# A change to a kernel

A Trainium2 kernel in raw Bass. Each change is traced through the code before it is run; then its result is given, and at the end why.

## The inputs

From the reference program:

~~~python
kernel_name = 'mk_recurrent_d2_jaxref_r8_d0f701'
~~~

The reference program's inputs, by name, type and shape:

~~~text
L0_attn_q: float32 [2, 1024, 256]
L0_attn_Wq: float32 [256, 2048]
L0_attn_bq: float32 [2048]
L0_attn_Wk: float32 [256, 128]
L0_attn_bk: float32 [128]
L0_attn_Wv: float32 [256, 128]
L0_attn_bv: float32 [128]
L0_attn_Wo: float32 [2048, 256]
L0_attn_bo: float32 [256]
L0_ffn_router_weight: float32 [64, 256]
L0_ffn_e_bias: float32 [64]
L0_ffn_w_gate: float32 [64, 256, 88]
L0_ffn_w_up: float32 [64, 256, 88]
L0_ffn_w_down: float32 [64, 88, 256]
L0_ffn_sh_gate: float32 [256, 88]
L0_ffn_sh_up: float32 [256, 88]
L0_ffn_sh_down: float32 [88, 256]
L1_attn_weight_qkv: float32 [384, 256]
L1_attn_weight_proj: float32 [256, 256]
L1_ffn_w_fc: float32 [1024, 256]
L1_ffn_w_proj: float32 [256, 1024]
~~~

## The kernel

This version passes the check below. Parts that the changes do not touch are left out, as marked.

~~~python
from contextlib import ExitStack
import concourse.bass as bass
from concourse import mybir
F32 = mybir.dt.float32
F16 = mybir.dt.float16
I32 = mybir.dt.int32
ACT = mybir.ActivationFunctionType
ALU = mybir.AluOpType
AX = mybir.AxisListType
P = 128
BATCH, SEQ, D = 2, 1024, 256
NTOK = BATCH * SEQ
NT = NTOK // P
KH = D // P
HQ, DH = 16, 128
NE, FF, TOPK, GROUPS, TOPG = 64, 88, 8, 8, 4
PER_G = NE // GROUPS
CAP = 128
ROUTE_SCALE = 2.5
NH1, NKV1, HD1 = 16, 4, 16
REP1 = NH1 // NKV1
GS1 = (REP1 + 2) * HD1
QKV1 = NKV1 * GS1
FF1 = 4 * D
QB = 128.0
EPS_LN, EPS_Q = 1e-5, 1e-6
SA, SB = 8, 16
GE = 16
NGE = NE // GE
BIG, SENTINEL = 3.0e38, -3.0e38
SKIP = 1.0e6
XR = 7
WG = 2
WR = 3
YS = 4
EARLY = 2
LATE = 4
STEPS = 4
BESIDE = (NT - EARLY - LATE) * STEPS
POOL_T0 = 10
SUM_AT, TERN_AT = 16, (22, 30, 38, 46)
SC = 4
NP = NT // 2
GT = 2
PREP = 11
ORDER = [p + NP * i for p in range(NP) for i in range(2)]
def beside(n):
    done, now = n * BESIDE // NE, (n + 1) * BESIDE // NE
    return (EARLY + done // STEPS, done % STEPS) if now > done else None
GATE_AT = (4, 6, 8)
MOMENTS_AT = 15
LATE_STEPS = [(i, step) for i in range(NT - LATE, NT) for step in range(STEPS)]
NEWTON, ROW_STEPS = 11, 8
RSQRT_SEED = 1597463007.0
WSCALE = 256.0
def build(nc, q, Wk, bk, Wv, bv, Wo, bo, rw, eb, wg, wu, wd, sg, su, sd, wqkv, wpo, wfc, wpj, out):
    x_v = q.rearrange("b (t p) d -> p (b t) d", p=P)
    out_v = out.rearrange("b (t p) d -> p (b t) d", p=P)
    tok_d = nc.dram_tensor("tok_d", (NTOK + P, D + NE), F32, kind="Internal").ap()
    acc_d = [nc.dram_tensor(f"acc_d{i}", (NTOK + P, D), F32, kind="Internal").ap() for i in range(2)]
    slot_d = nc.dram_tensor("slot_d", (NE * CAP,), F32, kind="Internal").ap()
    tok_v = tok_d.rearrange("(t p) d -> p t d", p=P)
    acc_v = [a.rearrange("(t p) d -> p t d", p=P) for a in acc_d]
    with ExitStack() as ctx:
        def sb(name, shape, dt=F32):
            return ctx.enter_context(nc.sbuf_tensor(name, shape, dt))
        def sem(name):
            return ctx.enter_context(nc.semaphore(name))
        two = [ctx.enter_context(nc.psum_tensor(f"two{i}", [P, 1024], F32)) for i in range(4)]
        def bk_(i):
            return two[i // 2][:, (i % 2) * 512:(i % 2) * 512 + 512]
        x = sb("x", [P, NT, D])
        xn = sb("xn", [P, NT, D])
        kT = sb("kT", [P, NTOK])
        vT = sb("vT", [P, NTOK])
        v = sb("v", [P, NT, DH])
        wfcT = sb("wfcT", [P, KH, FF1], F16)
        wpjT = sb("wpjT", [P, FF1 // P, D], F16)
        wqT_hi = sb("wqT_hi", [P, KH, QKV1], F16)
        wqT_lo = sb("wqT_lo", [P, KH, QKV1], F16)
        wpoT = sb("wpoT", [P, KH, D])
        WoS = sb("WoS", [P, D])
        rwT = sb("rwT", [P, KH, NE])
        sgu = sb("sgu", [P, 2, KH, FF])
        sdn = sb("sdn", [FF, D])
        bkc = sb("bkc", [P, 1])
        bks = sb("bks", [P, 1])
        bvc = sb("bvc", [P, 1])
        bo_b = sb("bo_b", [P, D])
        eb_b = sb("eb_b", [P, NE])
        ident = sb("ident", [P, P])
        ident16 = sb("ident16", [P, P], F16)
        ones = sb("ones", [P, P])
        ones16 = sb("ones16", [P, P], F16)
        before16 = sb("before16", [P, P], F16)
        tid_i = sb("tid_i", [P, NT], I32)
        tid = sb("tid", [P, NT])
        trash_i = sb("trash_i", [P, 1], I32)
        trash = sb("trash", [P, 1])
        diag = sb("diag", [P, GE])
        st = sb("st", [P, NT, 6])
        mv = sb("mv", [P, NT, 2])
        rstd = sb("rstd", [P, NT])
        gsum = sb("gsum", [P, 2])
        gwv = sb("gwv", [P, 2])
        thr = sb("thr", [P, 2])
        nthr = sb("nthr", [P, 2])
        gsp = sb("gsp", [P, NT, 12])
        gr = sb("gr", [P, NT, 12])
        mx8 = sb("mx8", [P, NT, 8])
        rep8 = sb("rep8", [P, NT, 8])
        gmask = sb("gmask", [P, NT, GROUPS])
        den = sb("den", [P, NT])
        rden = sb("rden", [P, NT])
        empty = sb("empty", [P, NE])
        slotR = sb("slotR", [P, NGE * SB])
        slotE = sb("slotE", [NE, CAP])
        idxE = sb("idxE", [P, NE], I32)
        nmax = sb("nmax", [P, NT])
        rsum = sb("rsum", [P, NT])
        rinv = sb("rinv", [P, NT])
        A = sb("A", [P, 8192])
        xT = A[:, 0:4096].rearrange("p (t k n) -> p t k n", t=NT, k=KH)
        Wo_s = A[:, 4096:8192].rearrange("p (h n) -> p h n", h=HQ)
        sh_t, sh_a = A[0:FF, 6144:6656], A[0:FF, 6656:7168]
        sh_h = [A[0:FF, 7168 + 512 * i:7680 + 512 * i] for i in range(2)]
        probs = [A[:, 1024 * i:1024 * i + 1024] for i in range(2)]
        probT = [A[:, 2048 + 1024 * i:3072 + 1024 * i].rearrange("p (i j) -> p i j", i=8) for i in range(2)]
        s0 = A[:, 4096:8192].rearrange("p (t d) -> p t d", t=NT)
        F = sb("F", [P, 15104])
        def f_te(i):
            return F[:, 1024 * i:1024 * i + 1024].rearrange("p (t e) -> p t e", t=NT)
        s_sig, s_sc, s_masked, s_rep, s_sel, s_w = f_te(0), f_te(1), f_te(4), f_te(5), f_te(6), f_te(7)
        t_hi1 = F[:, 2048:2560].rearrange("p (g j) -> p g j", j=4)
        t_lo1 = F[:, 2560:3072].rearrange("p (g j) -> p g j", j=4)
        t_hi2, t_m2, t_l2, t_lo2 = [F[:, 3072 + 256 * i:3328 + 256 * i].rearrange("p (g j) -> p g j", j=2)
                                    for i in range(4)]
        t_hi3, t_m3, t_l3, t_lo3 = [F[:, 4096 + 128 * i:4224 + 128 * i].rearrange("p (g j) -> p g j", j=1)
                                    for i in range(4)]
        pos_i, b_i, a_i = f_te(2).bitcast(I32), f_te(3).bitcast(I32), f_te(4).bitcast(I32)
        rw_s = F[0:NE, 5120:5120 + D]
        Wk_s, Wv_s = [F[:, 6144 + 256 * i:6400 + 256 * i].rearrange("p (k n) -> p k n", k=KH) for i in range(2)]
        H = F[:, 8192:10752].bitcast(F16)
        sel16 = H[:, 0:1024].rearrange("p (e t) -> p e t", t=NT)
        cum16 = H[:, 1024:2048].rearrange("p (e t) -> p e t", t=NT)
        keep16 = H[:, 2048:3072].rearrange("p (e t) -> p e t", t=NT)
        a16 = H[:, 3072:4096].rearrange("p (t e) -> p t e", t=NT)
        b16 = H[:, 4096:5120].rearrange("p (t e) -> p t e", t=NT)
        slot_m = F[:, 0:1024].rearrange("p (g e) -> p g e", e=GE)
        hot_a = F[:, 10752:14848].bitcast(F16).rearrange("p (t e a) -> p t e a", t=NT, a=SA)
        wfc_s = F[:, 0:2048].rearrange("p (c d) -> p c d", c=FF1 // P)
        wpj_s = F[:, 2048:4096].rearrange("p (c d) -> p c d", c=KH)
        wqkv_s = F[:, 4096:4864].rearrange("p (c d) -> p c d", c=QKV1 // P)
        wpo_s = F[:, 4864:5376].rearrange("p (c d) -> p c d", c=KH)
        tern_tmp = F[:, 8704:10752]
        acc1 = F[:, 10752:14848].rearrange("p (t d) -> p t d", t=NT)
        oT = [F[:, 14848 + 128 * i:14976 + 128 * i] for i in range(2)]
        at = [0]
        def l1(n):
            at[0] += n
            assert at[0] <= 10752, at
            return F[:, at[0] - n:at[0]]
        hiT = [l1(512).bitcast(F16) for _ in range(2)]
        loT = [l1(512).bitcast(F16) for _ in range(2)]
        hi16 = [l1(512).bitcast(F16) for _ in range(GT)]
        lo16 = [l1(512).bitcast(F16) for _ in range(GT)]
        xq = [l1(GT * D).rearrange("p (q d) -> p q d", q=GT) for _ in range(2)]
        qT_hi = l1(GT * D // 2).bitcast(F16).rearrange("p (q k n) -> p q k n", q=GT, k=KH)
        qT_lo = l1(GT * D // 2).bitcast(F16).rearrange("p (q k n) -> p q k n", q=GT, k=KH)
        s1 = [l1(GT * D).rearrange("p (q d) -> p q d", q=GT) for _ in range(2)]
        qkv1 = [l1(QKV1).rearrange("p (g c) -> p g c", c=GS1) for _ in range(2)]
        kv0 = [l1(NKV1 * 2 * HD1).rearrange("p (g c) -> p g c", c=2 * HD1) for _ in range(2)]
        pr = l1(D).rearrange("p (g r d) -> p g r d", r=REP1, d=HD1)
        dk, dv, hv, mid = [l1(NKV1 * HD1).rearrange("p (g d) -> p g d", d=HD1) for _ in range(4)]
        att = l1(GT * D).rearrange("p (s n) -> p s n", s=2)
        tg = [l1(GT * D).rearrange("p (s d) -> p s d", s=2) for _ in range(2)]
        tz = l1(GT * D).rearrange("p (q d) -> p q d", q=GT)
        zu = l1(GT * D).rearrange("p (q d) -> p q d", q=GT)
        W = sb("W", [P, 8192])
        hot_b = W[:, :].bitcast(F16).rearrange("p (b t e) -> p b t e", b=SB, t=NT)
        wgu = [W[:, 704 * r:704 * r + 704].rearrange("p (e m k f) -> p e m k f", e=WG, m=2, k=KH) for r in range(WR)]
        wdn = [W[0:FF, 2112 + 512 * r:2624 + 512 * r].rearrange("p (e n) -> p e n", e=WG) for r in range(WR)]
        xg = [W[:, 3648 + 320 * r:3968 + 320 * r] for r in range(XR)]
        xgT = [W[:, 5888 + 256 * r:6144 + 256 * r].rearrange("p (k n) -> p k n", k=KH) for r in range(2)]
        hT = [W[0:FF, 6400 + 128 * r:6528 + 128 * r] for r in range(2)]
        eth = [W[:, 6656 + 128 * r:6656 + 128 * r + FF] for r in range(2)]
        h = [W[:, 6912 + 128 * r:6912 + 128 * r + FF] for r in range(2)]
        gu = [bk_(6 + r)[:, 0:2 * FF] for r in range(2)]
        hT_bank = [bk_(6 + r)[0:FF, 256:256 + CAP] for r in range(2)]
        ysb = [W[:, 7168 + 256 * r:7424 + 256 * r] for r in range(YS)]
        hid = [W[:, 2048 * i:2048 * i + 2048].rearrange("p (q f) -> p q f", q=GT) for i in range(2)]
        sq = [W[:, 4096 + FF1 * i:4096 + FF1 * i + FF1] for i in range(GT)]
        attT = W[:, 6144:6144 + GT * D].rearrange("p (s k n) -> p s k n", s=2, k=KH)
        st1 = sb("st1", [P, GT, 6])
        mv1 = sb("mv1", [P, GT, 2])
        amax, qscale, hsum, nmean, ssq, hscale, hbias, tmpc = [
            sb(n, [P, GT]) for n in ("amax", "qscale", "hsum", "nmean", "ssq", "hscale", "hbias", "tmpc")]
        kvscale, fcscale, zhalf = [[sb(f"{n}{i}", [P, GT]) for i in range(2)] for n in ("kvscale", "fcscale", "zhalf")]
        gwc = sb("gwc", [P, 2])
        nv, ny, nt2 = [sb(n, [P, 4 * GT]) for n in ("nv", "ny", "nt2")]
        ni = sb("ni", [P, 4 * GT], I32)
        dif, td = [sb(n, [P, NH1]) for n in ("dif", "td")]
        ld_x = [sem(f"ld_x{c}") for c in range(4)]
        ld_w0 = sem("ld_w0")
        ld_w1 = sem("ld_w1")
        ld_wo = sem("ld_wo")
        ld_w2 = sem("ld_w2")
        ld_sh = sem("ld_sh")
        ld_e = [sem(f"ld_e{r}") for r in range(WR)]
        consts = sem("consts")
        pool_seq = sem("pool_seq")
        wos_done = sem("wos_done")
        dve = sem("dve_seq")
        act = sem("act_seq")
        ln1_var, ln1_std, xn_ready, xn_stored, w_ready, w_stored = [sem(n) for n in (
            "ln1_var", "ln1_std", "xn_ready", "xn_stored", "w_ready", "w_stored")]
        rwT_ps, rwT_ready, xT_ps, xT_ready, logits_ps, tanh_ready, bks_ready = [sem(n) for n in (
            "rwT_ps", "rwT_ready", "xT_ps", "xT_ready", "logits_ps", "tanh_ready", "bks_ready")]
        kv_ps, kv_ready, vt_ps, v_ready, gsum_ready, gw_ps, gw_ready, tern_ready, prep_ps, prep_ready, prep_lo = [sem(n) for n in (
            "kv_ps", "kv_ready", "vt_ps", "v_ready", "gsum_ready", "gw_ps", "gw_ready", "tern_ready", "prep_ps", "prep_ready", "prep_lo")]
        sel_ready, pos_ps, hot_a_ready, tid_ready, hot_ready, slot_ps, slotR_ready, slot_out, slot_in, idx_ps, idxE_ready = [
            sem(n) for n in ("sel_ready", "pos_ps", "hot_a_ready", "tid_ready", "hot_ready", "slot_ps", "slotR_ready", "slot_out", "slot_in",
                             "idx_ps", "idxE_ready")]
        sgu_ps, stanh_ready, shT_ready, sdn_ps, sy_ready, acc_init = [sem(n) for n in (
            "sgu_ps", "stanh_ready", "shT_ready", "sdn_ps", "sy_ready", "acc_init")]
        xg_ld = [sem(f"xg_ld{r}") for r in range(XR)]
        xgT_ps, xgT_ready, gu_ps, gtanh_ready, h_ready, hT_ps, hT_ready, y_ps, y_ready = [sem(n) for n in (
            "xgT_ps", "xgT_ready", "gu_ps", "gtanh_ready", "h_ready", "hT_ps", "hT_ready", "y_ps", "y_ready")]
        y_added = [sem(f"y_added{i}") for i in range(2)]
        acc_ld = [sem(f"acc_ld{i}") for i in range(NP)]
        sc_ps, nmax_ready, probs_ready, pT_ps, pT_act, pT_dve, o_ps, oT_ready, wo_ps, s0_ready = [sem(n) for n in (
            "sc_ps", "nmax_ready", "probs_ready", "pT_ps", "pT_act", "pT_dve", "o_ps", "oT_ready", "wo_ps", "s0_ready")]
        acc_ready, gate_ready, silu_ready, x1_ready, xq_ready, qT_ps, qT_hi_ready, qT_lo_ready = [sem(n) for n in (
            "acc_ready", "gate_ready", "silu_ready", "x1_ready", "xq_ready", "qT_ps", "qT_hi_ready", "qT_lo_ready")]
        scale_ready, qkv_ps, qkv_ready, prod_ready, dif_ready, td_ready, att0_ready, att_ready, attT_ps, attT_ready, s1_ps, s1_ready = [
            sem(n) for n in ("scale_ready", "qkv_ps", "qkv_ready", "prod_ready", "dif_ready", "td_ready", "att0_ready",
                             "att_ready", "attT_ps",
                             "attT_ready", "s1_ps", "s1_ready")]
        fc_ps, gelu_ready, nmean_ready, sq_ready, zhalf_ready, hi_ready, lo_ready, hT1_ps, hT1_ready = [
            sem(n) for n in ("fc_ps", "gelu_ready", "nmean_ready", "sq_ready", "zhalf_ready",
                             "hi_ready", "lo_ready", "hT1_ps", "hT1_ready")]
        z_ps, ztanh_ready, zu_ready, out_ready, out_stored = [sem(n) for n in (
            "z_ps", "ztanh_ready", "zu_ready", "out_ready", "out_stored")]
        def pair(a, p):
            return a.rearrange("p (s i) d -> p s i d", s=2)[:, :, p, :]
        def heads(a):
            return a.unsqueeze(2).to_broadcast([P, NKV1, REP1, HD1])
        att_h = [att[:, s_, :].rearrange("p (g r d) -> p g r d", r=REP1, d=HD1) for s_ in range(2)]
        block = ctx.enter_context(nc.Block())
        @block.sync
        def _(sp):
            for c in range(4):
                sp.dma_start(x[:, 4 * c:4 * c + 4, :], x_v[:, 4 * c:4 * c + 4, :]).then_inc(ld_x[c], 16)
            sp.dma_start(rw_s, rw).then_inc(ld_w0, 16)
            sp.dma_start(eb_b[:, :], eb.rearrange("(a n) -> a n", a=1).to_broadcast([P, NE])).then_inc(ld_w0, 16)
            for dst, src in ((Wk_s, Wk), (Wv_s, Wv)):
                sp.dma_start(dst[:, :, :], src.rearrange("(p k) n -> p k n", k=KH)).then_inc(ld_w0, 16)
            for dst, src in ((bkc, bk), (bvc, bv)):
                sp.dma_start(dst[:, :], src.rearrange("(p a) -> p a", a=1)).then_inc(ld_w0, 16)
            sp.dma_start(Wo_s, Wo.rearrange("(h p) n -> p h n", p=P)).then_inc(ld_wo, 16)
            for m, src in enumerate((sg, su)):
                sp.dma_start(sgu[:, m, :, :], src.rearrange("(p k) f -> p k f", k=KH)).then_inc(ld_sh, 16)
            sp.dma_start(sdn[:, :], sd).then_inc(ld_sh, 16)
            sp.dma_start(bo_b[:, :], bo.rearrange("(a n) -> a n", a=1).to_broadcast([P, D])).then_inc(ld_sh, 16)
            for c in range(4):
                sp.wait_ge(xn_ready, 4 * c + 4)
                sp.dma_start(tok_v[:, 4 * c:4 * c + 4, 0:D], xn[:, 4 * c:4 * c + 4, :]).then_inc(xn_stored, 16)
            sp.wait_ge(xn_ready, NT)
            sp.dma_start(tok_d[NTOK:NTOK + P, 0:D], xn[:, 0, :]).then_inc(xn_stored, 16)
            sp.wait_ge(w_ready, 1)
            sp.dma_start(tok_v[:, 0:NT, D:D + NE], s_w).then_inc(w_stored, 16)
            sp.dma_start(tok_d[NTOK:NTOK + P, D:D + NE], s_w[:, 0, :]).then_inc(w_stored, 16)
            def load_experts(g):
                r, e = g % WR, g * WG
                for m, src in enumerate((wg, wu)):
                    sp.dma_start(wgu[r][:, :, m, :, :].rearrange("p e k f -> p e (k f)"),
                                 src[e:e + WG].rearrange("e (p k) f -> p e (k f)", k=KH)).then_inc(ld_e[r], 16)
                sp.dma_start(wdn[r], wd[e:e + WG].rearrange("e f n -> f e n")).then_inc(ld_e[r], 16)
            sp.wait_ge(slot_ps, 1)
            for g in range(WR):
                load_experts(g)
            sp.wait_ge(slotR_ready, 1)
            sp.dma_start(slot_d.rearrange("(g p b) -> p g b", p=P, b=SB),
                         slotR[:, :].rearrange("p (g b) -> p g b", b=SB)).then_inc(slot_out, 16)
            sp.wait_ge(slot_out, 16)
            sp.dma_start(slotE[:, :], slot_d.rearrange("(e s) -> e s", s=CAP)).then_inc(slot_in, 16)
            for g in range(WR, NE // WG):
                sp.wait_ge(y_ps, WG * (g - WR + 1))
                load_experts(g)
                if g == 2 * WR:
                    sp.wait_ge(w_stored, 32)
                    sp.dma_start(wfc_s, wfc.rearrange("(c p) d -> p c d", p=P)).then_inc(ld_w1, 16)
                    sp.dma_start(wpj_s, wpj.rearrange("(c p) d -> p c d", p=P)).then_inc(ld_w1, 16)
                    sp.dma_start(wqkv_s, wqkv.rearrange("(c p) d -> p c d", p=P)).then_inc(ld_w2, 16)
                    sp.dma_start(wpo_s, wpo.rearrange("(c p) d -> p c d", p=P)).then_inc(ld_w2, 16)
            for i in range(2):
                sp.wait_ge(y_added[i], 16 * (NE // 2))
            for p in range(NP):
                for a, dst in zip(acc_v, (xn, acc1)):
                    sp.dma_start(pair(dst, p), a[:, 0:NT, :].rearrange("p (s i) d -> p s i d", s=2)[:, :, p, :])\
                        .then_inc(acc_ld[p], 16)
            for p in range(NP):
                for q_ in range(GT):
                    t = p + NP * q_
                    sp.wait_ge(out_ready, GT * p + q_ + 1)
                    sp.dma_start(out_v[:, t, :], x[:, t, :]).then_inc(out_stored, 16)
            sp.wait_ge(out_stored, 16 * NT)
        @block.gpsimd
        def _(pool):
            step = [0]
            def then(ins):
                step[0] += 1
                ins.then_inc(pool_seq, 1)
                pool.wait_ge(pool_seq, step[0])
            then(pool.memset(ident[:, :], 0.0))
            then(pool.affine_select(out=ident[:, :], in_=ident[:, :], compare_op=ALU.not_equal, fill=1.0,
                                    base=0, pattern=[[-1, P]], channel_multiplier=1))
            then(pool.tensor_copy(ident16[:, :], ident[:, :]))
            then(pool.memset(ones[:, :], 1.0))
            then(pool.memset(ones16[:, :], 1.0))
            then(pool.memset(before16[:, :], 0.0))
            then(pool.affine_select(out=before16[:, :], in_=before16[:, :], compare_op=ALU.is_gt, fill=-1.0,
                                    base=0, pattern=[[1, P]], channel_multiplier=-1))
            then(pool.iota(tid_i[:, :], [[P, NT]], base=1, channel_multiplier=1))
            then(pool.tensor_copy(tid[:, :], tid_i[:, :]))
            then(pool.iota(trash_i[:, :], [[0, 1]], base=NTOK + 1, channel_multiplier=1))
            then(pool.tensor_copy(trash[:, :], trash_i[:, :]))
            then(pool.affine_select(out=diag[:, :], in_=ones[:, 0:GE], compare_op=ALU.is_ge, fill=0.0,
                                    base=0, pattern=[[-SA, GE]], channel_multiplier=1))
            then(pool.affine_select(out=diag[:, :], in_=diag[:, :], compare_op=ALU.is_ge, fill=0.0,
                                    base=SA - 1, pattern=[[SA, GE]], channel_multiplier=-1))
            then(pool.memset(keep16, 1.0))
            then(pool.memset(keep16[:, :, 0:1], 0.0))
            then(pool.memset(rep8[:, :, :], SENTINEL))
            then(pool.memset(gsp[:, :, :], SENTINEL))
            then(pool.memset(nv[:, :], 1.0))
            pool.memset(gsum[:, :], 0.0).then_inc(consts, 1)
            pool.wait_ge(ld_wo, 16)
            then(pool.tensor_tensor(WoS[:, :], Wo_s[:, 0, :], Wo_s[:, 1, :], ALU.add))
            for h in range(2, HQ):
                ins = pool.tensor_tensor(WoS[:, :], WoS[:, :], Wo_s[:, h, :], ALU.add)
                if h < HQ - 1:
                    then(ins)
            ins.then_inc(wos_done, 1)
            def gather(n):
                if n >= XR:
                    pool.wait_ge(y_ready, n - XR + 1)
                pool.indirect_dma_start(out=xg[n % XR], out_offset=None, in_=tok_d[:, :],
                                        in_offset=bass.IndirectOffsetOnAxis(ap=idxE[:, n:n + 1], axis=0))\
                    .then_inc(xg_ld[n % XR], 16)
            pool.wait_ge(hot_a_ready, 1)
            for t in range(POOL_T0, NT):
                pool.tensor_tensor(hot_a[:, t].rearrange("p e a -> p (e a)"), hot_a[:, t].rearrange("p e a -> p (e a)"),
                                   tid[:, t:t + 1].to_broadcast([P, NE * SA]), ALU.mult).then_inc(tid_ready, 1)
            pool.wait_ge(idxE_ready, 1)
            pool.wait_ge(xn_stored, 5 * 16)
            pool.wait_ge(w_stored, 2 * 16)
            for n in range(XR - 1):
                gather(n)
            pool.wait_ge(acc_init, 10 * 16)
            for n in range(NE):
                if n + XR - 1 < NE:
                    gather(n + XR - 1)
                pool.wait_ge(y_ready, n + 1)
                if n >= 2:
                    pool.wait_ge(y_added[n % 2], 16 * (n // 2))
                pool.indirect_dma_start(out=acc_d[n % 2][:, :],
                                        out_offset=bass.IndirectOffsetOnAxis(ap=idxE[:, n:n + 1], axis=0),
                                        in_=ysb[n % YS], in_offset=None, compute_op=ALU.add)\
                    .then_inc(y_added[n % 2], 16)
            def total(p):
                pool.wait_ge(acc_ld[p], 32)
                pool.tensor_tensor(pair(xn, p), pair(xn, p), pair(acc1, p), ALU.add).then_inc(acc_ready, 1)
            def add_gated(p):
                pool.wait_ge(silu_ready, p + 1)
                pool.wait_ge(s0_ready, 2 * p + 2)
                then(pool.tensor_tensor(tg[p % 2], tg[p % 2], pair(s0, p), ALU.mult))
                pool.tensor_tensor(pair(x, p), pair(x, p), tg[p % 2], ALU.add).then_inc(x1_ready, 1)
            def score_products(p):
                pool.wait_ge(qkv_ready, 2 * p + 2)
                new, old = qkv1[p % 2], kv0[p % 2]
                if p:
                    pool.wait_ge(dif_ready, p)
                then(pool.tensor_tensor(dk, new[:, :, REP1 * HD1:GS1 - HD1], old[:, :, 0:HD1], ALU.subtract))
                pool.tensor_tensor(pr, new[:, :, 0:REP1 * HD1].rearrange("p g (r d) -> p g r d", r=REP1), heads(dk),
                                   ALU.mult).then_inc(prod_ready, 1)
                then(pool.tensor_tensor(dv, new[:, :, GS1 - HD1:GS1], old[:, :, HD1:2 * HD1], ALU.subtract))
                then(pool.tensor_scalar(hv, dv, 0.5, None, ALU.mult))
                then(pool.tensor_tensor(mid, hv, old[:, :, HD1:2 * HD1], ALU.add))
            def attend(p):
                pool.wait_ge(td_ready, p + 1)
                if p:
                    pool.wait_ge(attT_ps, p)
                then(pool.tensor_tensor(att_h[1], heads(hv), td[:, :].rearrange("p (g r) -> p g r", r=REP1).unsqueeze(3)
                                        .to_broadcast([P, NKV1, REP1, HD1]), ALU.mult))
                pool.tensor_tensor(att_h[1], att_h[1], heads(mid), ALU.add).then_inc(att_ready, 1)
            def low(n):
                pool.wait_ge(hi_ready, n + 1)
                pool.tensor_tensor(lo16[n % GT], hid[n // GT % 2][:, n % GT, :], hi16[n % GT], ALU.subtract)\
                    .then_inc(lo_ready, 1)
            def finish(n):
                q_, t = n % GT, n // GT + NP * (n % GT)
                pool.wait_ge(zu_ready, n + 1)
                pool.wait_ge(s1_ready, n // GT + 1)
                then(pool.tensor_tensor(zu[:, q_, :], zu[:, q_, :], s1[n // GT % 2][:, q_, :], ALU.mult))
                pool.tensor_tensor(x[:, t, :], x[:, t, :], zu[:, q_, :], ALU.add).then_inc(out_ready, 1)
            for p in range(4):
                total(p)
            for p in range(3):
                add_gated(p)
            score_products(0)
            for p in range(NP + 2):
                if p + 4 < NP:
                    total(p + 4)
                if p < NP:
                    attend(p)
                if p >= 2:
                    for q_ in range(GT):
                        finish(GT * (p - 2) + q_)
                if p + 3 < NP:
                    add_gated(p + 3)
                if p + 1 < NP:
                    score_products(p + 1)
                if p < NP:
                    for q_ in range(GT):
                        low(GT * p + q_)
        @block.scalar
        def _(sc):
            step = [0]
            def then(ins):
                step[0] += 1
                ins.then_inc(act, 1)
                sc.wait_ge(act, step[0])
            def root(c):
                sc.wait_ge(ln1_var, c + 1)
                sc.activation(rstd[:, 4 * c:4 * c + 4], rstd[:, 4 * c:4 * c + 4], ACT.Sqrt).then_inc(ln1_std, 1)
            root(0)
            sc.wait_ge(rwT_ps, 1)
            sc.activation(rwT[:, :, :], bk_(4)[:, 0:KH * NE].rearrange("p (k e) -> p k e", k=KH), ACT.Copy).then_inc(rwT_ready, 1)
            root(1)
            for t in range(NT):
                sc.wait_ge(xT_ps, t + 1)
                sc.activation(xT[:, t, :, :], bk_(t % 2)[:, 0:D].rearrange("p (k n) -> p k n", k=KH), ACT.Copy)\
                    .then_inc(xT_ready, 1)
                if t in (0, 3):
                    root(2 + t // 3)
            for c in range(2):
                sc.wait_ge(logits_ps, c + 1)
                sc.activation(s_sig[:, 8 * c:8 * c + 8, :], bk_(2 + c).rearrange("p (t e) -> p t e", t=8), ACT.Tanh,
                              scale=0.5).then_inc(tanh_ready, 1)
            def take_v(c):
                sc.wait_ge(vt_ps, c + 1)
                sc.activation(v[:, 4 * c:4 * c + 4, :], bk_(c % 2).rearrange("p (t d) -> p t d", t=4), ACT.Copy)\
                    .then_inc(v_ready, 1)
            sc.wait_ge(bks_ready, 1)
            for c in range(4):
                cols = slice(512 * c, 512 * c + 512)
                sc.wait_ge(kv_ps, 2 * c + 1)
                sc.activation(kT[:, cols], bk_(4 + 2 * (c % 2)), ACT.Identity, bias=bks[:, 0:1], scale=1.0 / DH)\
                    .then_inc(kv_ready, 1)
                sc.wait_ge(kv_ps, 2 * c + 2)
                sc.activation(vT[:, cols], bk_(5 + 2 * (c % 2)), ACT.Identity, bias=bvc[:, 0:1], scale=1.0)\
                    .then_inc(kv_ready, 1)
                if c:
                    take_v(c - 1)
            take_v(3)
            def shared_gate(c):
                sc.wait_ge(sgu_ps, c + 1)
                if c >= 1:
                    sc.wait_ge(shT_ready, c)
                sc.activation(sh_t, bk_(0)[0:FF, :], ACT.Tanh, scale=0.5).then_inc(stanh_ready, 1)
            def shared_out(c):
                for j in range(2):
                    sc.wait_ge(sdn_ps, 2 * c + j + 1)
                    t = SC * c + 2 * j
                    sc.activation(xn[:, t:t + 2, :], bk_(2 + j).rearrange("p (t d) -> p t d", t=2), ACT.Copy, scale=0.25)\
                        .then_inc(sy_ready, 1)
                sc.wait_ge(sy_ready, 2 * c + 2)
                for a in acc_v:
                    sc.dma_start(a[:, SC * c:SC * c + SC, :], xn[:, SC * c:SC * c + SC, :]).then_inc(acc_init, 16)
                if c == 0:
                    for a in acc_d:
                        sc.dma_start(a[NTOK:NTOK + P, :], xn[:, 0, :]).then_inc(acc_init, 16)
            sc.wait_ge(wos_done, 1)
            sc.wait_ge(xn_stored, 5 * 16)
            shared_gate(0)
            shared_gate(1)
            shared_out(0)
            def exps(t):
                sc.wait_ge(nmax_ready, t + 1)
                if t >= 2:
                    sc.wait_ge(pT_ps, 2 * (t - 1))
                sc.activation(probs[t % 2], two[2][:, :], ACT.Exp, bias=nmax[:, t:t + 1], scale=1.0,
                              accum_out=rsum[:, t:t + 1]).then_inc(probs_ready, 1)
# ... lines 495 to 533 left out
            def turn(n):
                sc.wait_ge(xgT_ps, n + 1)
                if n >= 2:
                    sc.wait_ge(gu_ps, n - 1)
                sc.activation(xgT[n % 2], bk_(2)[:, 0:D].rearrange("p (k n) -> p k n", k=KH), ACT.Copy)\
                    .then_inc(xgT_ready, 1)
            def take_h(n):
                sc.wait_ge(hT_ps, n + 1)
                if n >= 2:
                    sc.wait_ge(y_ps, n - 1)
                sc.activation(hT[n % 2], hT_bank[n % 2], ACT.Copy).then_inc(hT_ready, 1)
            turn(0)
            for n in range(NE):
# ... lines 547 to 549 left out
                if n >= 2:
                    sc.wait_ge(h_ready, n - 1)
                sc.activation(eth[n % 2], gu[n % 2][:, 0:FF], ACT.Tanh, scale=0.5).then_inc(gtanh_ready, 1)
                if beside(n):
                    attention_step(*beside(n))
# ... lines 555 to 566 left out
            def gate(p):
                sc.wait_ge(acc_ready, p + 1)
                if p >= 2:
                    sc.wait_ge(x1_ready, p - 1)
                sc.activation(tg[p % 2], pair(xn, p), ACT.Tanh, scale=0.5).then_inc(gate_ready, 1)
            def high_q(p):
                sc.wait_ge(qT_ps, p + 1)
                if p:
                    sc.wait_ge(fc_ps, GT * p)
                sc.activation(qT_hi, bk_(0).rearrange("p (q k n) -> p q k n", q=GT, k=KH), ACT.Copy).then_inc(qT_hi_ready, 1)
            def take_qkv(p):
                sc.wait_ge(scale_ready, 2 * p + 2)
                sc.wait_ge(qkv_ps, p + 1)
                if p >= 2:
                    sc.wait_ge(att_ready, p - 1)
                sc.activation(qkv1[p % 2], bk_(1)[:, 0:QKV1].rearrange("p (g c) -> p g c", g=NKV1), ACT.Copy,
                              scale=kvscale[p % 2][:, 1:2]).then_inc(qkv_ready, 1)
                sc.activation(kv0[p % 2], bk_(1)[:, QKV1:512].rearrange("p (g c) -> p g c", g=NKV1), ACT.Copy,
                              scale=kvscale[p % 2][:, 0:1]).then_inc(qkv_ready, 1)
            def gelu(n):
                q_ = n % GT
                sc.wait_ge(scale_ready, 2 * (n // GT) + 2)
                sc.wait_ge(fc_ps, n + 1)
                if n >= 2 * GT:
                    sc.wait_ge(lo_ready, n - 2 * GT + 1)
                sc.activation(hid[n // GT % 2][:, q_, :], two[1][:, :], ACT.Gelu, scale=fcscale[n // GT % 2][:, q_:q_ + 1],
                              accum_out=hsum[:, q_:q_ + 1]).then_inc(gelu_ready, 1)
            def square(n):
                q_ = n % GT
                sc.wait_ge(nmean_ready, n // GT + 1)
                sc.activation(sq[q_], hid[n // GT % 2][:, q_, :], ACT.Square, bias=nmean[:, q_:q_ + 1], scale=1.0,
                              accum_out=ssq[:, q_:q_ + 1]).then_inc(sq_ready, 1)
            def take_hT(n):
                sc.wait_ge(hT1_ps, n + 1)
                if n >= 2:
                    sc.wait_ge(z_ps, n - 1)
                sc.activation(hiT[n % 2], bk_(4).bitcast(F16), ACT.Copy).then_inc(hT1_ready, 1)
                sc.activation(loT[n % 2], bk_(5).bitcast(F16), ACT.Copy).then_inc(hT1_ready, 1)
            def own_value(p):
                if p:
                    sc.wait_ge(attT_ps, p)
                sc.activation(att_h[0], heads(kv0[p % 2][:, :, HD1:2 * HD1]), ACT.Copy).then_inc(att0_ready, 1)
            def half_tanh(p):
                sc.wait_ge(dif_ready, p + 1)
                sc.activation(td[:, :], dif[:, :], ACT.Tanh, scale=0.5 / HD1 ** 0.5).then_inc(td_ready, 1)
            def take_attT(p):
                sc.wait_ge(attT_ps, p + 1)
                sc.activation(attT, bk_(6).rearrange("p (s k n) -> p s k n", s=2, k=KH), ACT.Copy).then_inc(attT_ready, 1)
            def take_s1(p):
                sc.wait_ge(s1_ps, p + 1)
                if p >= 2:
                    sc.wait_ge(out_ready, GT * (p - 1))
                sc.wait_ge(zhalf_ready, p + 1)
                for q_ in range(GT):
                    ins = sc.activation(s1[p % 2][:, q_, :], bk_(6)[:, D * q_:D * q_ + D], ACT.Copy,
                                        scale=zhalf[p % 2][:, q_:q_ + 1])
                ins.then_inc(s1_ready, 1)
            def gate2(p):
                sc.wait_ge(z_ps, GT * p + GT)
                for q_ in range(GT):
                    sc.activation(tz[:, q_, :], bk_(7)[:, D * q_:D * q_ + D], ACT.Tanh, scale=zhalf[p % 2][:, q_:q_ + 1])\
                        .then_inc(ztanh_ready, 1)
# ... lines 629 to 670 left out
        def _(ve):
            step = [0]
            def mark(ins):
                step[0] += 1
                ins.then_inc(dve, 1)
                return step[0]
            def then(ins):
                ve.wait_ge(dve, mark(ins))
            def centre(c):
                cols = slice(4 * c, 4 * c + 4)
                ve.wait_ge(ln1_std, c + 1)
                then(ve.reciprocal(rstd[:, cols], rstd[:, cols]))
                for t in range(4 * c, 4 * c + 4):
                    ve.tensor_scalar(xn[:, t, :], x[:, t, :], mv[:, t, 0:1], rstd[:, t:t + 1], ALU.subtract, ALU.mult)\
                        .then_inc(xn_ready, 1)
# ... lines 686 to 699 left out
            def shared_product(c):
                ve.wait_ge(stanh_ready, c + 1)
                then(ve.scalar_tensor_tensor(out=sh_a, in0=sh_t, scalar=1.0, in1=bk_(0)[0:FF, :], op0=ALU.add, op1=ALU.mult))
                if c >= 2:
                    ve.wait_ge(sdn_ps, 2 * (c - 1))
                ve.tensor_tensor(sh_h[c % 2], sh_a, bk_(1)[0:FF, :], ALU.mult).then_inc(shT_ready, 1)
            def flat(a):
                return a.rearrange("p t e -> p (t e)")
# ... lines 708 to 757 left out
            def top(t):
                ve.wait_ge(sc_ps, t + 1)
                ve.tensor_reduce(nmax[:, t:t + 1], two[2][:, :], AX.X, ALU.max, negate=True).then_inc(nmax_ready, 1)
            def take_projected(t):
                ve.wait_ge(wo_ps, t + 1)
                ve.scalar_tensor_tensor(out=s0[:, ORDER[t], :], in0=bk_(1)[:, 0:D], scalar=rinv[:, t:t + 1], in1=bo_b[:, :],
                                        op0=ALU.mult, op1=ALU.add).then_inc(s0_ready, 1)
# ... lines 765 to 809 left out
            def put(n):
                ve.wait_ge(y_ps, n + 1)
                if n >= YS:
                    ve.wait_ge(y_added[n % 2], 16 * (n // 2 - 1))
                ve.tensor_scalar(ysb[n % YS], bk_(3)[:, 0:D], xg[n % XR][:, D + n:D + n + 1], 0.5, ALU.mult, ALU.mult)\
                    .then_inc(y_ready, 1)
            def thresholds():
                ve.wait_ge(gw_ready, 1)
                mark(ve.tensor_scalar(gwc[:, 0:1], gwv[:, 0:1], 1.0 / QB, None, ALU.mult))
                mark(ve.tensor_scalar(gwc[:, 1:2], gwv[:, 1:2], 0.5 / QB, None, ALU.mult))
                then(ve.tensor_scalar(thr[:, :], gwv[:, :], EPS_Q, 0.5, ALU.add, ALU.mult))
                then(ve.tensor_scalar(nthr[:, :], thr[:, :], -1.0, None, ALU.mult))
            def ternarise(m, c):
                w = (wfc_s, wpj_s)[m].rearrange("p c d -> p (c d)")[:, FF1 * c:FF1 * c + FF1]
                then(ve.tensor_scalar(tern_tmp[:, 0:FF1], w, nthr[:, m:m + 1], None, ALU.is_lt))
                ve.scalar_tensor_tensor(out=w, in0=w, scalar=thr[:, m:m + 1], in1=tern_tmp[:, 0:FF1], op0=ALU.is_gt,
                                        op1=ALU.subtract).then_inc(tern_ready, 1)
                ve.wait_ge(tern_ready, 2 * m + c + 1)
            for n in range(NE):
                ve.wait_ge(gtanh_ready, n + 1)
                if n >= 2:
                    ve.wait_ge(hT_ps, n - 1)
                then(ve.scalar_tensor_tensor(out=h[n % 2], in0=eth[n % 2], scalar=1.0, in1=gu[n % 2][:, 0:FF],
                                             op0=ALU.add, op1=ALU.mult))
                ve.tensor_tensor(h[n % 2], h[n % 2], gu[n % 2][:, FF:2 * FF], ALU.mult).then_inc(h_ready, 1)
                if n >= 2:
                    put(n - 2)
# ... lines 837 to 844 left out
            def low_weights(j):
                ve.wait_ge(prep_ready, 10 + j)
                ve.scalar_tensor_tensor(out=wqT_lo[:, j, :], in0=bk_(2 + (9 + j) % 2)[:, 0:QKV1], scalar=WSCALE,
                                        in1=wqT_hi[:, j, :], op0=ALU.mult, op1=ALU.subtract).then_inc(prep_lo, 1)
# ... lines 849 to 864 left out
            def silu(p):
                ve.wait_ge(gate_ready, p + 1)
                ve.scalar_tensor_tensor(out=tg[p % 2], in0=tg[p % 2], scalar=1.0, in1=pair(xn, p), op0=ALU.add, op1=ALU.mult)\
                    .then_inc(silu_ready, 1)
            def moments(p):
                ve.wait_ge(x1_ready, p + 1)
                for q_ in range(GT):
                    last = mark(ve.bn_stats(st1[:, q_, :], x[:, p + NP * q_, :]))
                ve.wait_ge(dve, last)
                for q_ in range(GT):
                    last = mark(ve.bn_aggr(mv1[:, q_, :], st1[:, q_, :]))
                ve.wait_ge(dve, last)
                var = mv1[:, :, 1]
                mark(ve.tensor_scalar(nv[:, 0:GT], var, EPS_LN, None, ALU.add))
                then(ve.tensor_scalar(nv[:, GT:2 * GT], var, 1.0 + EPS_Q, EPS_Q * EPS_LN, ALU.mult, ALU.add))
# ... lines 880 to 902 left out
            def scales_and_rows(p, cols):
                for k in range(NEWTON):
                    newton(k, cols)
                    if k < ROW_STEPS and p < NP:
                        quantise(k, p)
                    elif ROW_STEPS <= k < ROW_STEPS + GT and 4 <= p:
                        silu2(GT * (p - 4) + k - ROW_STEPS)
                ve.wait_ge(dve, newton_at[0])
            def product_scales(p):
                if p >= 2:
                    ve.wait_ge(qkv_ready, 2 * (p - 1))
                    ve.wait_ge(gelu_ready, GT * (p - 1))
                ve.scalar_tensor_tensor(out=kvscale[p % 2][:, :], in0=amax[:, :], scalar=1.0 / (QB * WSCALE),
                                        in1=ny[:, 0:GT], op0=ALU.mult, op1=ALU.mult).then_inc(scale_ready, 1)
                ve.scalar_tensor_tensor(out=fcscale[p % 2][:, :], in0=amax[:, :], scalar=gwc[:, 0:1], in1=ny[:, GT:2 * GT],
                                        op0=ALU.mult, op1=ALU.mult).then_inc(scale_ready, 1)
            def low_q(p):
                ve.wait_ge(qT_hi_ready, p + 1)
                ve.tensor_tensor(qT_lo, bk_(0).rearrange("p (q k n) -> p q k n", q=GT, k=KH), qT_hi, ALU.subtract)\
                    .then_inc(qT_lo_ready, 1)
            def score_difference(p):
                ve.wait_ge(prod_ready, p + 1)
                ve.tensor_reduce(dif[:, :].rearrange("p (g r) -> p g r", r=REP1), pr, AX.X, ALU.add).then_inc(dif_ready, 1)
            def means(p):
                ve.wait_ge(gelu_ready, GT * p + GT)
                ve.wait_ge(dve, step[0])
                ve.tensor_scalar(nmean[:, :], hsum[:, :], -1.0 / FF1, None, ALU.mult).then_inc(nmean_ready, 1)
            def spreads(p):
                for q_ in range(GT):
                    ve.wait_ge(sq_ready, GT * p + q_ + 1)
                    mark(ve.tensor_reduce(nv[:, 3 * GT + q_:3 * GT + q_ + 1], sq[q_], AX.X, ALU.max))
                then(ve.tensor_scalar(nv[:, 2 * GT:3 * GT], ssq[:, :], 1.0 / FF1, EPS_Q, ALU.mult, ALU.add))
            def hidden_scales(p):
                mark(ve.tensor_scalar(hscale[:, :], ny[:, 3 * GT:], QB, None, ALU.mult))
                got = mark(ve.tensor_tensor(tmpc[:, :], nv[:, 3 * GT:], ny[:, 3 * GT:], ALU.mult))
                ve.wait_ge(dve, got - 1)
                mark(ve.tensor_tensor(hbias[:, :], hscale[:, :], nmean[:, :], ALU.mult))
                ve.wait_ge(dve, got)
                if p >= 2:
                    ve.wait_ge(ztanh_ready, GT * (p - 1))
                    ve.wait_ge(s1_ready, p - 1)
                ve.scalar_tensor_tensor(out=zhalf[p % 2][:, :], in0=tmpc[:, :], scalar=gwc[:, 1:2], in1=ny[:, 2 * GT:3 * GT],
                                        op0=ALU.mult, op1=ALU.mult).then_inc(zhalf_ready, 1)
# ... lines 946 to 958 left out
            def silu2(n):
                p, q_ = n // GT, n % GT
                ve.wait_ge(ztanh_ready, GT * p + GT)
                if p:
                    ve.wait_ge(out_ready, GT * (p - 1) + q_ + 1)
                ve.scalar_tensor_tensor(out=zu[:, q_, :], in0=tz[:, q_, :], scalar=1.0, in1=bk_(7)[:, D * q_:D * q_ + D],
                                        op0=ALU.add, op1=ALU.mult).then_inc(zu_ready, 1)
# ... lines 966 to 1005 left out
        def _(pe):
# ... lines 1007 to 1012 left out
            def logits(t):
                pe.wait_ge(xT_ready, t + 1)
                for k in range(KH):
                    ins = pe.matmul(bk_(2 + t // 8)[:, NE * (t % 8):NE * (t % 8) + NE], xT[:, t, k, :], rwT[:, k, :],
                                    start=(k == 0), stop=(k == KH - 1))
                if t % 8 == 7:
                    ins.then_inc(logits_ps, 1)
# ... lines 1020 to 1032 left out
            def turn_v(c):
                pe.wait_ge(kv_ready, 2 * c + 2)
                if c >= 2:
                    pe.wait_ge(v_ready, c - 1)
                for t in range(4):
                    at = P * (4 * c + t)
                    ins = pe.transpose(bk_(c % 2)[:, P * t:P * t + P], vT[:, at:at + P], ident[:, :])
                ins.then_inc(vt_ps, 1)
# ... lines 1041 to 1053 left out
            def shared_up(c):
                if c:
                    pe.wait_ge(shT_ready, c)
                for m in range(2):
                    for k in range(KH):
                        ins = pe.matmul(bk_(m)[0:FF, :], sgu[:, m, k, :], xT[:, SC * c:SC * c + SC, k, :], start=(k == 0),
                                        stop=(k == KH - 1))
                ins.then_inc(sgu_ps, 1)
            def shared_down(c):
                pe.wait_ge(shT_ready, c + 1)
                for j in range(2):
                    if c:
                        pe.wait_ge(sy_ready, 2 * (c - 1) + j + 1)
                    for i in range(2):
                        at = P * (2 * j + i)
                        ins = pe.matmul(bk_(2 + j)[:, D * i:D * i + D], sh_h[c % 2][:, at:at + P], sdn[:, :], start=True,
                                        stop=True)
                    ins.then_inc(sdn_ps, 1)
            def positions():
                pe.wait_ge(sel_ready, 1)
                pe.wait_ge(kv_ready, 8)
                for h in range(2):
                    es = slice(32 * h, 32 * h + 32)
                    pe.matmul(bk_(6 + h), before16[:, :], sel16[:, es, :].rearrange("p e t -> p (e t)"), start=True,
                              stop=False)
                    ins = pe.matmul(bk_(6 + h), ones16[:, :], cum16[:, es, :].rearrange("p e t -> p (e t)"), start=False,
                                    stop=True)
                ins.then_inc(pos_ps, 1)
# ... lines 1082 to 1088 left out
            def score(t):
                if t:
                    pe.wait_ge(probs_ready, t)
                for h in range(2):
                    at = (ORDER[t] // NP) * SEQ + 512 * h
                    rows = slice(P * ORDER[t], P * ORDER[t] + P)
                    ins = pe.matmul(two[2][:, 512 * h:512 * h + 512], vT[:, rows], kT[:, at:at + 512],
                                    start=True, stop=True)
                ins.then_inc(sc_ps, 1)
            def turn_probs(t, h):
                pe.wait_ge(probs_ready, t + 1)
                if h:
                    pe.wait_ge(pT_act, t + 1)
                elif t:
                    pe.wait_ge(pT_dve, t)
                for i in range(4):
                    ins = pe.transpose(bk_(0)[:, P * i:P * i + P], probs[t % 2][:, 512 * h + P * i:512 * h + P * i + P],
                                       ident[:, :])
                ins.then_inc(pT_ps, 1)
            def project0(t):
                pe.wait_ge(oT_ready, t + 1)
                pe.matmul(bk_(1)[:, 0:D], oT[t % 2], WoS[:, :], start=True, stop=True).then_inc(wo_ps, 1)
# ... lines 1111 to 1147 left out
            def turn(n):
                pe.wait_ge(xg_ld[n % XR], 16 * (n // XR + 1))
                if n:
                    pe.wait_ge(xgT_ready, n)
                for k in range(KH):
                    ins = pe.transpose(bk_(2)[:, P * k:P * k + P],
                                       xg[n % XR][:, 0:D].rearrange("p (n k) -> p k n", k=KH)[:, k, :], ident[:, :])
                ins.then_inc(xgT_ps, 1)
            def up(n):
                pe.wait_ge(xgT_ready, n + 1)
                r = (n // WG) % WR
                pe.wait_ge(ld_e[r], 48 * (n // WG // WR + 1))
                if n >= 2:
                    pe.wait_ge(hT_ready, n - 1)
                for k in range(KH):
                    ins = pe.matmul(gu[n % 2].rearrange("p (m f) -> p m f", m=2), xgT[n % 2][:, k, :],
                                    wgu[r][:, n % WG, :, k, :], start=(k == 0), stop=(k == KH - 1))
                ins.then_inc(gu_ps, 1)
            def turn_h(n):
                pe.wait_ge(h_ready, n + 1)
                pe.transpose(hT_bank[n % 2], h[n % 2], ident[:, :]).then_inc(hT_ps, 1)
            def down(n):
                pe.wait_ge(hT_ready, n + 1)
                if n:
                    pe.wait_ge(y_ready, n)
                pe.matmul(bk_(3)[:, 0:D], hT[n % 2], wdn[(n // WG) % WR][:, n % WG, :], start=True, stop=True)\
                    .then_inc(y_ps, 1)
            pe.wait_ge(sy_ready, NT // 2)
# ... lines 1176 to 1220 left out
            def turn_q(p):
                pe.wait_ge(xq_ready, p + 1)
                if p:
                    pe.wait_ge(qT_lo_ready, p)
                for q_ in range(GT):
                    for k in range(KH):
                        ins = pe.transpose(bk_(0)[:, D * q_ + P * k:D * q_ + P * k + P], xq[p % 2][:, q_, P * k:P * k + P],
                                           ident[:, :])
                ins.then_inc(qT_ps, 1)
            def qkv(p):
                pe.wait_ge(qT_lo_ready, p + 1)
                if p:
                    pe.wait_ge(qkv_ready, 2 * p)
                for q_, cols, width in ((1, slice(0, QKV1), GS1), (0, slice(QKV1, 512), 2 * HD1)):
                    i = 0
                    for k in range(KH):
                        for part, w in ((qT_hi, wqT_hi), (qT_lo, wqT_hi), (qT_hi, wqT_lo)):
                            rhs = w[:, k, :].rearrange("p (g c) -> p g c", c=GS1)[:, :, GS1 - width:GS1]
                            ins = pe.matmul(bk_(1)[:, cols], part[:, q_, k, :], rhs, start=(i == 0), stop=(i == 5))
                            i += 1
                ins.then_inc(qkv_ps, 1)
            def fc(n):
                if n:
                    pe.wait_ge(gelu_ready, n)
                for h in range(2):
                    for i, (k, part) in enumerate((k, part) for k in range(KH) for part in (qT_hi, qT_lo)):
                        ins = pe.matmul(bk_(2 + h), part[:, n % GT, k, :], wfcT[:, k, 512 * h:512 * h + 512],
                                        start=(i == 0), stop=(i == 3))
                ins.then_inc(fc_ps, 1)
            def turn_att(p):
                pe.wait_ge(att0_ready, p + 1)
                pe.wait_ge(att_ready, p + 1)
                if p:
                    pe.wait_ge(s1_ready, p)
                for s_ in range(2):
                    for k in range(KH):
                        ins = pe.transpose(bk_(6)[:, D * s_ + P * k:D * s_ + P * k + P], att[:, s_, P * k:P * k + P],
                                           ident[:, :])
                ins.then_inc(attT_ps, 1)
            def project(p):
                pe.wait_ge(attT_ready, p + 1)
                for s_ in range(2):
                    for k in range(KH):
                        ins = pe.matmul(bk_(6)[:, D * s_:D * s_ + D], attT[:, s_, k, :], wpoT[:, k, :],
                                        start=(k == 0), stop=(k == KH - 1))
                ins.then_inc(s1_ps, 1)
            def turn_hidden(n):
                pe.wait_ge(lo_ready, n + 1)
                if n:
                    pe.wait_ge(hT1_ready, 2 * n)
                for b, part in ((4, hi16), (5, lo16)):
                    for k in range(FF1 // P):
                        ins = pe.transpose(bk_(b).bitcast(F16)[:, P * k:P * k + P], part[n % GT][:, P * k:P * k + P],
                                           ident16[:, :])
                ins.then_inc(hT1_ps, 1)
            def down1(n):
                pe.wait_ge(hT1_ready, 2 * n + 2)
                if n >= GT:
                    pe.wait_ge(zu_ready, n // GT * GT)
                i = 0
                for k in range(FF1 // P):
                    for part in (hiT, loT):
                        ins = pe.matmul(bk_(7)[:, D * (n % GT):D * (n % GT) + D], part[n % 2][:, P * k:P * k + P],
                                        wpjT[:, k, :], start=(i == 0), stop=(i == 2 * FF1 // P - 1))
                        i += 1
                ins.then_inc(z_ps, 1)
# ... lines 1287 to 1312 left out
_INS = ["L0_attn_q", "L0_attn_Wk", "L0_attn_bk", "L0_attn_Wv", "L0_attn_bv", "L0_attn_Wo", "L0_attn_bo",
        "L0_ffn_router_weight", "L0_ffn_e_bias", "L0_ffn_w_gate", "L0_ffn_w_up", "L0_ffn_w_down", "L0_ffn_sh_gate",
        "L0_ffn_sh_up", "L0_ffn_sh_down", "L1_attn_weight_qkv", "L1_attn_weight_proj", "L1_ffn_w_fc", "L1_ffn_w_proj"]
def kernel(**inputs):
# ... lines 1317 to 1322 left out
    for name in _INS:
        a = _np.ascontiguousarray(inputs[name])
        arrays[f"in_{name}"] = a
        args.append(nc.dram_tensor(f"in_{name}", a.shape, _mybir.dt.from_np(a.dtype), kind="ExternalInput").ap())
    out = nc.dram_tensor("out_0", (BATCH, SEQ, D), F32, kind="ExternalOutput").ap()
# ... lines 1328 to 1331 left out
~~~

## The check

Each version is built for the chip and then run in the instruction-level simulator with its race detector on. The run must end, and the outputs must be finite and agree with the reference within bounds. A version can fail by a data race, a semaphore race, a deadlock, NaN or inf, wrong values, a read of memory that it has not written, or a refusal by the build. The simulator fills memory that was never written with NaN and refuses most reads of bytes that still belong to an earlier tile. The race detector takes semaphore waits and drains, with what follows from them, as order. Queue order serves between TensorE's matmuls and transposes, except in the row-tile case below; on another engine it does not order a compute instruction's write after an earlier compute instruction's read, whatever the distance. It also counts as data races, when nothing orders them, two engines on one PSUM bank and 32-partition quadrant, reads included; two matmuls from different row tiles of one tiling mode into one bank and quadrant; and two Pool instructions in which different Q7 cores both read or both write the same 16 partitions, the cores being counted from each operand's start partition. A wait on an engine's compute instruction covers its earlier compute instructions. Most reads of SBUF or PSUM bytes last written under another tensor's name are refused, padding included.

## Change 1, to the kernel above

~~~diff
--- before.py
+++ after.py
@@ -31,7 +31,7 @@
 SKIP = 1.0e6
 XR = 7
 WG = 2
-WR = 3
+WR = 5
 YS = 4
 EARLY = 2
 LATE = 4
@@ -178,8 +178,9 @@
         zu = l1(GT * D).rearrange("p (q d) -> p q d", q=GT)
         W = sb("W", [P, 8192])
         hot_b = W[:, :].bitcast(F16).rearrange("p (b t e) -> p b t e", b=SB, t=NT)
-        wgu = [W[:, 704 * r:704 * r + 704].rearrange("p (e m k f) -> p e m k f", e=WG, m=2, k=KH) for r in range(WR)]
-        wdn = [W[0:FF, 2112 + 512 * r:2624 + 512 * r].rearrange("p (e n) -> p e n", e=WG) for r in range(WR)]
+        ring = [W[:, 1216 * r:1216 * r + 1216] for r in range(3)] + [F[:, 5376 + 1216 * r:6592 + 1216 * r] for r in range(2)]
+        wgu = [w[:, 0:704].rearrange("p (e m k f) -> p e m k f", e=WG, m=2, k=KH) for w in ring]
+        wdn = [w[0:FF, 704:1216].rearrange("p (e n) -> p e n", e=WG) for w in ring]
         xg = [W[:, 3648 + 320 * r:3968 + 320 * r] for r in range(XR)]
         xgT = [W[:, 5888 + 256 * r:6144 + 256 * r].rearrange("p (k n) -> p k n", k=KH) for r in range(2)]
         hT = [W[0:FF, 6400 + 128 * r:6528 + 128 * r] for r in range(2)]
@@ -278,6 +279,8 @@
                 sp.dma_start(wdn[r], wd[e:e + WG].rearrange("e f n -> f e n")).then_inc(ld_e[r], 16)
             sp.wait_ge(slot_ps, 1)
             for g in range(WR):
+                if g == WR - 1:
+                    sp.wait_ge(w_stored, 32)
                 load_experts(g)
             sp.wait_ge(slotR_ready, 1)
             sp.dma_start(slot_d.rearrange("(g p b) -> p g b", p=P, b=SB),
@@ -287,8 +290,7 @@
             for g in range(WR, NE // WG):
                 sp.wait_ge(y_ps, WG * (g - WR + 1))
                 load_experts(g)
-                if g == 2 * WR:
-                    sp.wait_ge(w_stored, 32)
+                if g == WR + 1:
                     sp.dma_start(wfc_s, wfc.rearrange("(c p) d -> p c d", p=P)).then_inc(ld_w1, 16)
                     sp.dma_start(wpj_s, wpj.rearrange("(c p) d -> p c d", p=P)).then_inc(ld_w1, 16)
                     sp.dma_start(wqkv_s, wqkv.rearrange("(c p) d -> p c d", p=P)).then_inc(ld_w2, 16)
~~~

### Trace

1. Hunks in order.
- `WR` goes from 3 to 5; this changes the `ld_e` count, slot `g % WR`, and the SP and PE counts.
- `ring` replaces the two layouts: three slots of 1216 columns in `W`, two in `F` from column 5376. `wgu` takes 0:704 of a slot, `wdn` 704:1216.
- In the prefetch, `sp.wait_ge(w_stored, 32)` now stands before group 4.
- The layer-1 weight loads are gated by `g == WR + 1`, and their `w_stored` wait is gone.

2. Slot shapes. A `wgu` group has WG·2·KH·FF = 2·2·2·88 = 704 columns, and `wdn` has 2·256 = 512, so 1216 holds. The `W` slots are 0:1216, 1216:2432 and 2432:3648; `xg` begins at 3648. The `F` slots are 5376:6592 and 6592:7808, inside 15104. PE reads both operands from SBUF in fp32, and `wdn` keeps partitions 0:88 like `hT`. Names stay `W` and `F`, and each DMA writes the bytes later read. Layout is legal.

3. Semaphore total. Adding the lists gives 128 before and 130 now, below the 256 that the Trainium skill gives per NeuronCore in its overview page.

4. Ring counts. Groups run 0 to 31. Group 5 waits `y_ps` 2·(5−5+1) = 2, so experts 0 and 1 of slot 0 are done. Group 17 (slot 2) waits 26, which covers group 12, experts 24 and 25. Group 31 (slot 1) waits 54, covering group 26, experts 52 and 53. The `y_ps` matmul is each slot's last reader; `up` comes earlier on PE, and the PSUM page states that matmuls complete in order.

5. Load counts. `up(0)` needs `ld_e[0]` 48; `up(10)`, group 5, needs 96; `up(62)`, group 31, needs 48·(31//5+1) = 336 on slot 1, which receives groups 1, 6, 11, 16, 21, 26, 31: seven loads. Three DMAs share one semaphore, but only full sums of 48 are waited for, and the next trio is issued only after the previous sum was consumed. No early pass exists.

6. What lived in `F[5376:7808]`? `s_rep` is 5120:6144, `s_sel` 6144:7168, `s_w` 7168:8192, and `Wk_s`/`Wv_s` 6144:6656. Slot 3 ends at 6592, below `s_w`. Slot 4 takes 7168:7808 of `s_w`, which the two SP stores read. Does the write beat them? The wait for 32 stands before `load_experts(4)`, and both stores give 16 each, so both have landed.

7. Is slot 3 free when group 3 is issued? SP has passed `w_ready` 1 and `slot_ps` 1. The first covers DVE work up to the weights; the second follows the slot matmuls, which need the hot tables. `Wk_s` and `Wv_s` were staged before the routing reused those columns. The routing lines are left out, so a late reader of `s_sel` after the hot tables cannot be excluded by printed text; the printed ones show none. `slotR`, `empty` and `idxE` are separate tensors, and `slot_m` is 0:1024.

8. Concurrent users of the region in the expert loop. `wqkv_s` is 4096:4864 and `wpo_s` 4864:5376, ending exactly where slot 3 starts. `tern_tmp` is 8704:10752, `acc1` 10752:14848, `oT` 14848 on. None touches 5376:7808.

9. Layer-1 buffers. `l1` adds up: `xq` 4096:5120, `qT_hi` 5120:5376, `qT_lo` 5376:5632, `s1` to 6656, `qkv1` to 7424, `kv0` to 7680, `pr` to 7936. Could these be written while group 28 or 29 (slots 3, 4) is read? `total` waits `acc_ld`, whose DMAs follow `y_added` 16·32 on both; each add follows `y_ready`, hence every `y_ps`. `take_qkv` and `score_products` hang from `x1_ready` through the row chain. Ordered.

10. Layer-1 weight loads. Old 2·WR and new WR+1 are both 6, but the gate falls from `y_ps` 8 to 4. Writes cover `F[0:5376]`: routing scratch and `slot_m`. `y_ps` 4 needs a gathered row 3, hence `idxE_ready` and the earlier DVE work, and Pool's own `w_stored` 32. The removed wait guarded `s_w` at 7168, outside these writes. Consumers start later, in the expert loop or after it; earlier arrival of `ld_w1` and `ld_w2` does not alter their counts.

11. Deadlock? The new SP wait depends only on SP's two issued DMAs, whose gate `w_ready` was already passed. It precedes the `slotR` store, but neither store depends on that. Groups 0 to 4 need nothing from the experts; group 5 needs only expert 1.

12. The riskiest access is group 4's DMA over `s_w`, closed by the moved `sp.wait_ge(w_stored, 32)`; next is group 3 over `s_sel`, closed by `slot_ps` and `w_ready` as far as printed. No fault was found, so the forecast is a pass, with the unseen routing lines as residual doubt.

Verdict before the run: it passes the check (chance of passing: 88 in 100).

### Result

The version passed the check.

## Why change 1 passed

A near version failed with a data race:

~~~text
RaceCondition: Single-core race (core 0)
WRITE(F) without proper synchronization with prior op READ(F) that updates w_stored to 16, but this WRITE only waited on w_stored >= 0. Both are SDMA packets (numbered per (queue, engine) ring, over the whole run, in the order their producers registered them): prior is packets on HWDGE queue of SP (qSPDynamicHW) engines 0,1,2,3,4,5,6,7,8,9,10,11,12,13,14,15 (#20 on engine 0); current is packets on HWDGE queue of SP (qSPDynamicHW) engines 0,1,2,3,4,5,6,7,8,9,10 (#36 on engine 0): the two DMAs spray these bytes over their engines differently (or the simulator does not know which engine moves whi [cut]
[cut]
~~~

From that version to this one:

~~~diff
--- before.py
+++ after.py
@@ -280,4 +280,6 @@
             sp.wait_ge(slot_ps, 1)
             for g in range(WR):
+                if g == WR - 1:
+                    sp.wait_ge(w_stored, 32)
                 load_experts(g)
             sp.wait_ge(slotR_ready, 1)
@@ -289,6 +291,5 @@
                 sp.wait_ge(y_ps, WG * (g - WR + 1))
                 load_experts(g)
-                if g == 2 * WR:
-                    sp.wait_ge(w_stored, 32)
+                if g == WR + 1:
                     sp.dma_start(wfc_s, wfc.rearrange("(c p) d -> p c d", p=P)).then_inc(ld_w1, 16)
                     sp.dma_start(wpj_s, wpj.rearrange("(c p) d -> p c d", p=P)).then_inc(ld_w1, 16)
~~~

The place most easily broken is `load_experts(4)`. Ring slot 4 is `F[:, 6592:7808]`, while `s_w` is 7168:8192, so the slot overlaps `s_w` in 7168:7808. Its `wdn` part, 7296:7808, lies wholly inside. SP issues the two stores that read `s_w` earlier, but issue order does not complete a read. In this version `sp.wait_ge(w_stored, 32)` stands before group 4, and each store adds 16, so both have finished.

The near version had that wait only at `g == 2 * WR`, which is group 10 with five slots, after group 4 had been written. Its message names a READ of `F` that brings `w_stored` to 16, the first store, and a WRITE that waited for `w_stored >= 0`. The write uses engines 0 to 10. The DMA page's rule gives k = 11 for 88 partitions, which fits `wdn`, so the pair is likely the `s_w` store and the `wdn` load of group 4.

Rule that decides it: a DMA that overwrites bytes another DMA reads, and sprays them over its engines differently, must be ordered after that DMA's completion, here by the wait for its full count. The DMA page says that different engines are unordered, and the message applies this. Group 3 ends at 6592, below `s_w`, so it needs no such wait. The layer-1 loads cover 0:5376, so they did not need the removed one either.

On a chip. No chip run of this version is shown, and a pass in the simulator leaves that open.

The trace in hindsight. The forecast was right. Step 6 decided it: slot 4 shares 7168:7808 with `s_w`, and the moved wait for 32 closes the overlap. The recount agrees: 128 semaphores before and 130 now, `y_ps` waits 2, 26 and 54, `ld_e` 336 after seven loads, and a layer-1 gate falling from 8 to 4. Step 7 rested partly on left-out routing lines for `s_sel` and for the staged `Wk_s` and `Wv_s`; the pass settles for the simulator that no unordered reader remained. Step 8 did not see `attention_step` or the preparation code, and the pass settles that doubt likewise.

To carry over. When a prefetch ring grows into columns that an earlier store still reads, compute each new slot's column range and check that the store's full completion wait stands before the first load of the overlapping slot, not merely somewhere later on the same queue.
